# A change to a kernel

A Trainium2 kernel in Tile. Each change is traced through the code before it is run; then its result is given, and at the end why.

## The reference

~~~python
import numpy as np
import jax
import jax.numpy as jnp
def _softmax(x, axis=-1):
    return jax.nn.softmax(x, axis=axis)
def _gelu(x):
    return jax.nn.gelu(x, approximate=True)
def _silu(x):
    return jax.nn.silu(x)
def _sigmoid(x):
    return jax.nn.sigmoid(x)
def _layernorm(x, axis=-1, eps=1e-5):
    m = jnp.mean(x, axis=axis, keepdims=True)
    v = jnp.var(x, axis=axis, keepdims=True)
    return (x - m) / jnp.sqrt(v + eps)
def _scatter_add(tgt, idx, src, axis=0):
    return tgt.at[idx].add(src)
def _segment_sum(src, seg, n):
    return jax.ops.segment_sum(src, seg, n)
kernel_name = 'mk_adj_resnorm_d1_adj_64_67bb22'
def setup_inputs(seed: int = 0):
    np.random.seed(seed)
    _w = jnp.asarray
    def _rec_inputs():
        import jax
        import jax.numpy as jnp
        _gk = jax.random.key(seed)
        x = -0.000929 + 1 * jax.random.normal(jax.random.fold_in(_gk, 1), (8, 2048, 64), jnp.float32)
        _w = (1.0 + jnp.arange(2048, dtype=jnp.float32)) ** -0.5
        _w = _w / _w.mean()
        _pij = jnp.clip(0.00390625 * _w[:, None] * _w[None, :], 0.0, 1.0)
        _a = jax.random.uniform(jax.random.fold_in(_gk, 2), (2048, 2048)) < _pij
        adj = _a.astype(jnp.int32)
        return x, adj
    x, adj = _rec_inputs()
    def _L0_gnn_setup():
        import jax, jax.numpy as jnp
        import numpy as np
        NEG = -1e+16
        LN_EPS = 1e-05
        def _gat_layer(h, mask, b):
            scores = jnp.einsum('...nd,...md->...nm', h, h)
            scores = jnp.where(mask, scores, NEG)
            attn = jax.nn.softmax(scores, axis=-1)
            return jnp.einsum('...nm,...md->...nd', attn, h) + b
        key = jax.random.key(seed)
        ks = jax.random.split(key, 6)
        B, N, C, H, D = (8, 2048, 64, 4, 64)
        x = jax.random.normal(ks[0], (B, N, C), dtype=jnp.float32)
        graph = jax.random.randint(ks[1], (N, N), 0, 2, dtype=jnp.int32)
        bnd_h = float(np.sqrt(6.0 / (C + D)))
        Wh = jax.random.uniform(ks[2], (H, D, C), jnp.float32, -bnd_h, bnd_h)
        bh = jnp.zeros((H, D), jnp.float32)
        bnd_o = float(np.sqrt(6.0 / (H * D + D)))
        Wo = jax.random.uniform(ks[3], (D, H * D), jnp.float32, -bnd_o, bnd_o)
        bo = jnp.zeros((D,), jnp.float32)
        gamma = jnp.ones((D,), jnp.float32)
        beta = jnp.zeros((D,), jnp.float32)
        return {'x': x, 'graph': graph, 'Wh': Wh, 'bh': bh, 'Wo': Wo, 'bo': bo, 'gamma': gamma, 'beta': beta}
    _L0_gnn_all = _L0_gnn_setup()
    _L0_gnn_in = {k: v for k, v in _L0_gnn_all.items() if k in ('Wh', 'bh', 'Wo', 'bo', 'gamma', 'beta', )}
    del _L0_gnn_all
    return {
        "x": x,
        "adj": adj,
        "L0_gnn_Wh": _L0_gnn_in["Wh"],
        "L0_gnn_bh": _L0_gnn_in["bh"],
        "L0_gnn_Wo": _L0_gnn_in["Wo"],
        "L0_gnn_bo": _L0_gnn_in["bo"],
        "L0_gnn_gamma": _L0_gnn_in["gamma"],
        "L0_gnn_beta": _L0_gnn_in["beta"],
    }
def reference(x, adj, L0_gnn_Wh, L0_gnn_bh, L0_gnn_Wo, L0_gnn_bo, L0_gnn_gamma, L0_gnn_beta):
    import jax
    import jax.numpy as jnp
    def _L0_gnn_ref(x, graph, Wh, bh, Wo, bo, gamma, beta):
        import jax, jax.numpy as jnp
        import numpy as np
        NEG = -1e+16
        LN_EPS = 1e-05
        def _gat_layer(h, mask, b):
            scores = jnp.einsum('...nd,...md->...nm', h, h)
            scores = jnp.where(mask, scores, NEG)
            attn = jax.nn.softmax(scores, axis=-1)
            return jnp.einsum('...nm,...md->...nd', attn, h) + b
        B, N, C = x.shape
        H, D, _ = Wh.shape
        mask = graph + jnp.eye(N, dtype=graph.dtype) > 0
        h = jnp.einsum('bnc,hdc->bhnd', x, Wh)
        out_h = _gat_layer(h, mask[None, None], bh[None, :, None, :])
        cat = jnp.transpose(out_h, (0, 2, 1, 3)).reshape(B, N, H * D)
        z = jax.nn.leaky_relu(cat, negative_slope=0.2)
        h2 = jnp.einsum('bnk,dk->bnd', z, Wo)
        out2 = _gat_layer(h2, mask[None], bo)
        z2 = jax.nn.leaky_relu(out2, negative_slope=0.2)
        mu = jnp.mean(z2, axis=-1, keepdims=True)
        var = jnp.mean(jnp.square(z2 - mu), axis=-1, keepdims=True)
        out = (z2 - mu) * jax.lax.rsqrt(var + LN_EPS) * gamma + beta
        return out
    x = _layernorm(x + _L0_gnn_ref(x, adj, L0_gnn_Wh, L0_gnn_bh, L0_gnn_Wo, L0_gnn_bo, L0_gnn_gamma, L0_gnn_beta), axis=-1)
    return x
~~~

## The kernel

This version passes the check below. Parts that the changes do not touch are left out, as marked.

~~~python
from contextlib import ExitStack
import math
import concourse.bass as bass
import concourse.tile as tile
from concourse import mybir
from concourse.masks import make_identity
from concourse._compat import with_exitstack
F32 = mybir.dt.float32
I32 = mybir.dt.int32
BF16 = mybir.dt.bfloat16
U8 = mybir.dt.uint8
U16 = mybir.dt.uint16
# ... lines 13 to 28 left out
def general_kernel(ctx: ExitStack, tc: tile.TileContext, x, adj, Wh, bh, Wo, bo, gamma, beta, out):
    nc = tc.nc
    B, N, C = x.shape
    H, D, _ = Wh.shape
    P = 128
    NB = N // P
    GI = 2
    GR = GI * P
    NG = NB // GI
    HP = H // 2
    HALF = N // 2
    const = ctx.enter_context(tc.tile_pool(name="const", bufs=1))
    big = ctx.enter_context(tc.tile_pool(name="big", bufs=1))
    epool = ctx.enter_context(tc.tile_pool(name="epool", bufs=4 * GI))
    work = ctx.enter_context(tc.tile_pool(name="work", bufs=1))
    small = ctx.enter_context(tc.tile_pool(name="small", bufs=8))
    psum = ctx.enter_context(tc.tile_pool(name="psum", bufs=2, space=bass.MemoryType.PSUM))
# ... lines 46 to 49 left out
    turn = [0]
    def evacuate(dst, src):
        turn[0] += 1
        if turn[0] % 2:
            nc.scalar.copy(dst, src)
# ... lines 55 to 99 left out
    hNs = [big.tile([P, NB, 3, D], F32, name=f"hN{k}") for k in range(2)]
    h2N = big.tile([P, NB, 3, D], F32, name="h2N")
# ... lines 102 to 112 left out
    class Unit:
# ... lines 114 to 117 left out
        def prepare(self):
# ... lines 119 to 123 left out
            n, rows = self.n, slice(self.b2 * C, (self.b2 + 1) * C)
            w = whT[rows, self.hp * P:(self.hp + 1) * P]
            xt = xT[self.bp]
            self.hT = big.tile([P, N], F32, tag="hT", name=f"hT{n}")
            for c in range(N // 512):
                p = bank(f"ph{n}_{c}")
                nc.tensor.matmul(p, w, xt[rows, c * 512:(c + 1) * 512], start=True, stop=True)
                evacuate(self.hT[:, c * 512:(c + 1) * 512], p)
            self.hN = hNs[n % 2]
            for c in range(NB // 4):
                p = bank(f"pn{n}_{c}")
                for k in range(4):
                    m = 4 * c + k
                    nc.tensor.matmul(p[:, k * P:(k + 1) * P], xt[rows, m * P:(m + 1) * P], w,
# ... lines 138 to 141 left out
        def scores(self, g, step):
# ... lines 143 to 152 left out
            for c in range(HALF // 512):
                for j in range(2):
                    rows = slice(j * D, (j + 1) * D)
                    c0 = half * HALF + c * 512
                    nc.tensor.matmul(ps[j][:, c * 512:(c + 1) * 512], self.hT[rows, r * P:(r + 1) * P],
                                     self.hT[rows, c0:c0 + 512], start=True, stop=True)
# ... lines 159 to 167 left out
        def values(self, g, between):
            n = self.n
            O = [psum.tile([P, GR], F32, tag=f"o{j}", name=f"o{n}_{g}_{j}", bufs=1) for j in range(2)]
            def turned(m):
# ... lines 172 to 176 left out
                t = work.tile([P, 512], F32, tag="et", name=f"et{n}_{g}_{m}", bufs=2)
                if m % 8 in (1, 4, 7):
                    nc.vector.tensor_copy(t, p)
                else:
                    nc.scalar.copy(t, p)
                return t
            t = None
            for m in range(NB):
# ... lines 185 to 188 left out
                ahead = turned(m + 1) if m + 1 < NB else None
                for j in range(2):
                    nc.tensor.matmul(O[j], self.hN[:, m, j:j + 2, :].rearrange("p a d -> p (a d)"),
                                     t[:, j * GR:(j + 1) * GR], start=(m == 0), stop=(m == NB - 1))
# ... lines 193 to 197 left out
            rz = work.tile([P, GR], F32, tag="rz", name=f"rz{n}_{g}")
            z = work.tile([P, GR], F32, tag="z", name=f"z{n}_{g}")
# ... lines 200 to 207 left out
        def project(self, g, z):
            p = bank(f"pp{self.n}_{g}")
            w = woT[:, self.hp, :]
            rows = slice(self.b2 * D, (self.b2 + 1) * D)
            nc.tensor.matmul(p[rows, :GR], w, z, start=True, stop=True)
# ... lines 213 to 215 left out
            hT = h2T[rows, g * GR:(g + 1) * GR]
            hN = h2N[:, g * GI:(g + 1) * GI, 2 * self.b2, :]
            pn = p[:, GR:GR + GI * D].rearrange("p (i d) -> p i d", i=GI)
            if self.hp == 0:
                nc.vector.tensor_copy(hT, p[rows, :GR])
                nc.vector.tensor_copy(hN, pn)
            else:
                nc.vector.tensor_add(hT, hT, p[rows, :GR])
                nc.vector.tensor_add(hN, hN, pn)
        def finish(self, g, z):
# ... lines 226 to 231 left out
            rows = p.rearrange("p (s k d) -> p s k d", s=2, d=D)
            y = work.tile([P, K, D], F32, tag="y", name=f"y{n}_{g}", bufs=2)
            def norm(src, tag):
                st = small.tile([P, 4, K], F32, tag="st", name=f"st{n}_{g}_{tag}", bufs=2)
                sq = work.tile([P, K, D], F32, tag="rz", name=f"sq{n}_{g}_{tag}")
# ... lines 237 to 244 left out
            norm(rows[:, 0], 0)
            nc.vector.tensor_mul(y, y, gam.unsqueeze(1).to_broadcast([P, K, D]))
            nc.vector.tensor_add(y, y, bet.unsqueeze(1).to_broadcast([P, K, D]))
            nc.vector.tensor_add(y, y, rows[:, 1])
# ... lines 249 to 260 left out
    todo = [(u, g) for u in units for g in range(NG)]
# ... lines 262 to 264 left out
    for k, (u, g) in enumerate(todo):
# ... lines 266 to 277 left out
        if u.second and u.bp + 1 < B // 2:
            if g == NG - 5:
                xst = load_x(u.bp + 1)
            if g == NG - 3:
# ... lines 282 to 292 left out
def fast_kernel(ctx: ExitStack, tc: tile.TileContext, x, adj, Wh, bh, Wo, bo, gamma, beta, out, flag):
    nc = tc.nc
    B, N, C = x.shape
    H, D, _ = Wh.shape
    P = 128
    NB = N // P
# ... lines 299 to 302 left out
    ROW = Q * PW
    PO = 2 * (D + 1)
    NS = (N - BASE) // SET
    NG = (NS + 1) // 2
    M = SET * H
    GM = 2 * Q * SET
# ... lines 309 to 314 left out
    assert NS * SET == N - BASE and HUB % 4 == 0 and BASE <= HUB <= 64 and NS % S10 == 0 and (NS - ROT) % S10 == 0
# ... lines 316 to 331 left out
    const = ctx.enter_context(tc.tile_pool(name="const", bufs=1))
    dram = ctx.enter_context(tc.tile_pool(name="scratch", bufs=1, space=bass.MemoryType.DRAM))
    stage = ExitStack()
    early = stage.enter_context(tc.tile_pool(name="early", bufs=1))
    ROWS = 10
    rowp = stage.enter_context(tc.tile_pool(name="rowp", bufs=ROWS))
    work = stage.enter_context(tc.tile_pool(name="work", bufs=2))
    begin = ExitStack()
    psum = begin.enter_context(tc.tile_pool(name="psum", bufs=2, space=bass.MemoryType.PSUM))
    def two(name, tag="s", **kw):
        return psum.tile([P, 2, 512], F32, tag=tag, name=name, **kw)
    def half(k):
        return slice(k * 64, (k + 1) * 64)
    def rows_tile(name):
        return rowp.tile([P, Q, PW], F32, tag="rows", name=name)
# ... lines 347 to 363 left out
    table1 = dram.tile([N, ROW], F32, name="table1")
    table2 = dram.tile([N, ROW], F32, name="table2")
    NV = (NS + 7) // 8
    rall = const.tile([P, NG + 2, 8], F32, name="rall")
# ... lines 368 to 374 left out
    maskh = const.tile([P, NB, HUB * H], U8, name="maskh")
# ... lines 376 to 383 left out
    def start_x(i):
        t = xrow[i] = rows_tile(f"x{i}")
# ... lines 386 to 388 left out
        runs = list(spans(i * P, P))
# ... lines 390 to 395 left out
    def save_x(i):
        nc.sync.dma_start(out=table1[i * P:(i + 1) * P, :], in_=xrow[i].rearrange("n q c -> n (q c)"))
# ... lines 398 to 421 left out
    held = {}
# ... lines 423 to 425 left out
    def make_powers():
# ... lines 427 to 432 left out
        count = held["count"] = work.tile([P, 2, 512], F32, tag="xTg", name="count", bufs=3).rearrange("p a b -> p (a b)").bitcast(I32)
# ... lines 434 to 439 left out
    def make_numbers():
        n = HALFN // (SEG // 2)
        count = held.pop("count")
# ... lines 443 to 448 left out
    def weights():
        pw = two("pw")
# ... lines 451 to 458 left out
        for r in range(2):
            nc.scalar.copy(whT[half(r), :], pw[half(r), r, H * D:])
    def more_weights():
        po = two("po")
# ... lines 463 to 465 left out
    def turn(tp, rows):
        for q in range(Q):
            nc.tensor.transpose(tp[:, q * P:(q + 1) * P], rows[:, q, 1:1 + P], ident)
    def leaky(cat, n, name):
        z = work.tile([P, HP, 2, n], F32, tag="z", name=name, bufs=3)
# ... lines 471 to 497 left out
    def hub_mask():
        pm = two("pm")
        for m in range(NB):
# ... lines 501 to 511 left out
    def hub_by_sets(c):
        k = slice(c * SET // 4, (c + 1) * SET // 4)
        nc.scalar.copy(hubs.rearrange("n (s k) -> n s k", k=SET)[:, :, k],
                       hubm[:, BASE:].rearrange("n (k s) -> n s k", s=NS)[:, :, k])
    def hub_mask_sets():
        pm = [two(f"pms{k}") for k in range(2)]
# ... lines 518 to 528 left out
    def hub_columns():
        py = two("pyh")
# ... lines 531 to 536 left out
    def turn_x(i):
        tp = two(f"px{i}")
        turn(tp[:, 0, :], xrow[i])
        nc.scalar.copy(xT[:, :, i * P:(i + 1) * P], tp[:, 0, :].rearrange("c (q n) -> c q n", q=Q))
    def hub_scores(i, t, lower=False):
        sp = two(f"sh{i}_{t}")
# ... lines 543 to 561 left out
    def hub_values(i, t):
        for v in range(2):
            for k in range(2):
                for p in range(2):
                    for u in range(2):
                        c0 = (2 * p + k) * HW + (2 * v + u) * HV
                        nc.tensor.matmul(hubo[t][half(u), v, k * PO + p * K1:k * PO + (p + 1) * K1], es[t][:, c0:c0 + 64],
                                         xrow[i][:, 2 * t + k, sums(p)], start=(i == 0 and k == 0 and p == 0),
                                         stop=(i == NB - 1), skip_group_check=True)
    def hub_end(t):
        op = hubo[t][:, :, :2 * PO].rearrange("a v (k c) -> a v k c", k=2)
        r = rall[:, NG + t, :].rearrange("a (v k p) -> a v k p", v=2, k=2)
# ... lines 574 to 579 left out
    def hub_later(t, new):
        n = 2 * HUB
        osb = hub_osb[t]
        def turn_back():
# ... lines 584 to 587 left out
            ot = held["oth", t] = work.tile([P, H, n], F32, tag="ot", name=f"otbh{t}")
            nc.scalar.copy(ot.rearrange("c h (w n) -> c h w n", w=8),
                           pt.rearrange("c (w n) -> c w n", w=8)[:, :, :HV].rearrange("c w (n h) -> c h w n", h=H))
        def through_heads():
            cat = new(f"cath{t}", "C")
            project(held.pop(("oth", t)), cat, n)
            z = held["zh", t] = leaky(cat, n, f"zh{t}")
            leak(z)
        def to_table():
            z = held.pop(("zh", t))
# ... lines 598 to 616 left out
    def load_adj(r, t, m):
# ... lines 618 to 630 left out
        if m == 1:
# ... lines 632 to 634 left out
            for h in range(2):
# ... lines 636 to 643 left out
                assert c + w <= NS
# ... lines 645 to 652 left out
    def keep_keys(dst, pk):
        w = HALFN // (SEG // 2)
        nc.scalar.copy(dst.rearrange("p (j q) -> p j q", q=w), pk.rearrange("p b c -> p (b c)").rearrange("p (q j) -> p j q", q=w))
# ... lines 656 to 671 left out
    def pick(r):
# ... lines 673 to 675 left out
        def top(src, dst, last):
            def job():
# ... lines 678 to 680 left out
            return job
# ... lines 682 to 695 left out
        runs = [(64 * k, s0 + w_r * k, min(w_r, n_r - w_r * k)) for k in range((n_r + w_r - 1) // w_r)]
        def slots():
            nc.vector.tensor_copy(over[:, 2 * r + 1:2 * r + 2], best[:, P - 1:P])
            pb = two(f"pb{r}")[:, 0, :] if r == 0 else bank[0]
# ... lines 700 to 702 left out
            t = work.tile([P, 14, SET], I32, tag="member", name=f"spare{r}").rearrange("p s k -> p (s k)")
# ... lines 704 to 706 left out
        slots.turns = True
        todo.append(slots)
        def members(a, b):
            def job():
                w = b - a
                t = work.tile([P, 14, SET], I32, tag="member", name=f"member{a}")
# ... lines 713 to 717 left out
            return job
# ... lines 719 to 722 left out
    rows = {}
# ... lines 724 to 729 left out
    def gather(table, s, layer, new):
        t = rows[layer, s] = new(f"g{layer}_{s}")
        if layer == 1:
            s = set0(s // 2) + s % 2
        bound = {} if layer == 2 and place(s) < RING else dict(bounds_check=N - 1, oob_is_err=False)
        nc.gpsimd.indirect_dma_start(out=t.rearrange("n q c -> n (q c)"), out_offset=None, in_=table,
                                     in_offset=bass.IndirectOffsetOnAxis(ap=index[:, s:s + 1], axis=0), **bound)
    def own_rows(m):
        s0, w = quad(m)
        t = held["x", m] = work.tile([P, 2 * GM], F32, tag="xo", name=f"xo{m}", bufs=2)
        src = xT[:, :, BASE:].rearrange("c q (k s) -> c s q k", s=NS)[:, s0:s0 + w]
        nc.gpsimd.tensor_copy(t[:, :w * Q * SET].rearrange("c (s q k) -> c s q k", s=w, q=Q), src)
    def columns(g, cat):
        n = quad(g // 2)[1] * Q * SET
        for k in range(2):
            nc.tensor.matmul(cat[:, k, :n], gram[:, g % 2 * 2 + k, :], held["x", g // 2][:, :n], start=True, stop=True)
    def keep_columns(g, cat):
        n = quad(g // 2)[1] * Q * SET
        if g % 2 == 0:
            held["y", g // 2] = work.tile([P, 2 * GM, H], F32, tag="yg", name=f"y{g // 2}", bufs=2)
        nc.scalar.copy(held["y", g // 2][:, :n, g % 2 * 2:g % 2 * 2 + 2], cat[:, :, :n].rearrange("p a n -> p n a"))
    def scores(g, sp):
        xt = held.pop(("T", 1, g)).rearrange("c j (q n) -> c j q n", q=Q)
        y = held["y", g // 2][:, g % 2 * GM:(g % 2 + 1) * GM, :].rearrange("p n h -> p (n h)")
# ... lines 754 to 770 left out
    def values(g, op):
        e = es[g % 2]
        rw = [rows.pop((1, 2 * g + j)) for j in range(2)]
# ... lines 774 to 779 left out
    def invert(g, op):
        v = op.rearrange("a j (k c) -> a (j k) c", k=2)[:, :, :2 * (D + 2)].rearrange("a w (s c) -> a w s c", s=2)
        osb = held["o", g] = work.tile([P, 4, 2, D], F32, tag="osb", name=f"osb{g}")
# ... lines 783 to 788 left out
    def turn_values(g, op):
        osb = held.pop(("o", g))
        for w in range(4):
            nc.tensor.transpose(turned(op)[:, w, :], osb[:RC, w].rearrange("a s c -> a (s c)"), ident[:RC, :RC])
    def keep_values(g, op):
        ot = held["ot", g] = work.tile([P, H, GM], F32, tag="ot", name=f"otb{g}")
        v = turned(op)
        for p in range(2):
            nc.scalar.copy(ot.rearrange("c h (p w n) -> c p h w n", p=2, w=4)[:, p],
                           v[:, :, p * 64:p * 64 + M].rearrange("c w (n h) -> c h w n", h=H))
    def second_maps(g, ph):
        z = held.pop(("z", g))
        for hp in range(HP):
            for p in range(2):
                src = z[:, hp, :, p * 4 * SET:(p + 1) * 4 * SET].rearrange("k s (w n) -> k s w n", w=4)
                dst = ph[half(p), :].rearrange("k (w s n) -> k s w n", w=4, s=2)
                nc.tensor.matmul(dst, woT[:, hp, :], src, start=(hp == 0), stop=(hp == HP - 1))
    def keep_own(g, ph):
        t = held["own", g] = work.tile([P, GM], F32, tag="own", name=f"own{g}")
        nc.vector.tensor_copy(t, ph)
        nc.gpsimd.tensor_copy(own[:, :, set0(g) * SET:(set0(g) + 2) * SET].rearrange("c q (j n) -> c j q n", j=2),
                              t.rearrange("c (j q n) -> c j q n", j=2, q=Q))
    def second_rows(g, pr):
        nc.tensor.transpose(pr, held.pop(("own", g)), ident)
    def keep_rows(g, pr):
        r = rowts[g % 4]
        nc.vector.tensor_tensor(r[:GM, 1:1 + P], pr, bob[:GM].rearrange("n p d -> n (p d)"), OP.add)
        dst = table2[BASE:, :].rearrange("(n s) (q c) -> s q n c", s=NS, q=Q)
        for j in range(2):
            (nc.scalar if j and g >= NG - 2 else nc.sync).dma_start(out=dst[set0(g) + j], in_=r[j * Q * SET:(j + 1) * Q * SET])
    xbs = [early.tile([P, 8, D], F32, name="xb"), share[5][:, :8 * D].rearrange("p (b d) -> p b d", b=8)]
    table3 = dram.tile([NV + 1, P, 8 * D], F32, name="table3")
    def nodes(v, ap, tile):
        four = tile.rearrange("(t n) b d -> n t b d", n=32)
        for a in range(2):
            s = 8 * v + 4 * a
            w = min(4, NS - s)
            if w <= 0:
                continue
            for t in range(4):
                p0 = t * 32 + a * SET
                rest = ap[2 * (t % 2) + t // 2::4, BASE:, :].rearrange("f (k s) c -> k f s c", s=NS)[1:, :, s:s + w, :]
                yield (tile[p0 + 1:p0 + SET].rearrange("p (f w) c -> p f (w c)", f=2)[:, :, :w * D],
                       rest.rearrange("k f s c -> k f (s c)"))
            for s1, node, n in firsts(s, w):
                for t in range(2):
                    k0 = s1 - s
                    yield (four[a * SET][2 * t:2 * t + 2].rearrange("u (f w) c -> u f (w c)", f=2)[:, :, k0 * D:(k0 + n) * D],
                           ap.rearrange("(f u v) n c -> v u f (n c)", f=2, u=2)[t, :, :, node * D:(node + n) * D])
    def load_own(v):
        t = xbs[v % len(xbs)]
        if v == NV:
            for p in range(2):
                nc.sync.dma_start(out=t[p * 64:p * 64 + HUB, :Q], in_=x[p::2, :HUB, :].rearrange("q n c -> n q c"))
            return
        for dst, src in nodes(v, x, t):
            nc.sync.dma_start(out=dst, in_=src)
    def add_beta(v):
        t = xbs[v % len(xbs)]
        nc.vector.tensor_tensor(t, t, bet.unsqueeze(1).to_broadcast([P, 8, D]), OP.add)
        nc.sync.dma_start(out=table3[v], in_=t.rearrange("p b d -> p (b d)"))
    todo = {}
    def more(n):
        for _ in range(n):
            if pieces:
                load_adj(*pieces.pop(0))
    make_powers()
    nc.gpsimd.memset(over, 0.0)
    nc.gpsimd.memset(cand, 0.0)
    make_lows()
    more(2)
    turn_x(0)
    weights()
    hub_links()
    hub_columns()
    load_x(2)
    load_x(3)
    picks = []
    def some(n):
        for _ in range(n):
            if picks:
                picks.pop(0)()
    def turns():
        return bool(picks) and getattr(picks[0], "turns", False)
    for e in es:
# ... lines 874 to 886 stand in the diff
                saved += 1
        if i == 9:
            load_parameters()
            nc.gpsimd.memset(rall[:, NG:, :], 1.0)
            nc.gpsimd.memset(rall2, 1.0)
            for k in range(SET):
                nc.gpsimd.memset(bits[:, k:k + 1], N << k)
            nc.gpsimd.memset(shifts[:, 2:3], EPS)
            nc.gpsimd.memset(ones, 1.0)
            for t in rowts + xbs[:1]:
                nc.gpsimd.memset(t, 1.0)
        for t in range(2):
            hub_scores(i, t, i == 0 or i > 13 or i > 4 and t == 1)
            if t == 0 and i + 1 < NB:
                turn_x(i + 1)
            if pend:
                hub_values(*pend)
            pend = i, t
            if t == 1 and i == 0:
                hub_mask()
                more_weights()
                make_numbers()
            if t == 1 and i in (2, 4):
# ... lines 910 to 924 stand in the diff
        keep_columns(g, cat)
    hub_values(*pend)
    assert saved == NB
    rest = [job for job in picks if getattr(job, "later", False)]
# ... lines 929 to 944 stand in the diff
    def one(name, tag):
        return psum1.tile([P, 2, 512], F32, tag=tag, name=name)
    def late_two(name):
        return one(name, "S")
    NU = (NS + 3) // 4
    sets = [[NS - 1]] + [list(range(4 * u, 4 * u + 4)) for u in range(NU - 1)]
    assert NS % 8 == 1
    def side(u):
        return (u - 1) % 2 if u else 0
    bd = [t.rearrange("p (k q n) -> p k q n", k=4, q=Q) for t in (share[2][:, :512], share[2][:, 512:], share[4])]
    es2 = [t.rearrange("p (b k n) -> p b k n", b=2 * Q, k=4) for t in share[:2]]
    esh = [share[5][:, k * 488:(k + 1) * 488] for k in range(2)]
    ownb = share[3][:, :Q * 2 * HUB].rearrange("c (q p n) -> c q p n", q=Q, p=2)
    linked = maskh[:, 1:10, :].rearrange("p m n -> p (m n)")[:, :NS * SET].rearrange("p (s k) -> p s k", k=SET)
    def spread_own(u):
        w = len(sets[u])
        for p in range(2):
            src = own[half(p), :, sets[u][0] * SET:(sets[u][0] + w) * SET]
            nc.scalar.copy(bd[u % 3][half(p), :w, :, 16 * p:16 * p + SET], src.rearrange("c q (k n) -> c k q n", k=w))
    def clear_own():
        nc.vector.memset(ownb, 0.0)
        for p in range(2):
            nc.vector.tensor_copy(ownb[half(p), :, p, :], ownh[half(p)].rearrange("c t (k n) -> c (t k) n", k=2))
    def clear_ends():
        nc.vector.memset(es2[0][:, :, :, 2 * SET:], 1.0)
        nc.vector.memset(es2[0][:, :, :1, SET:2 * SET], 1.0)
    def link():
        for k in (slice(0, RING - 1), slice(NS - 1, NS)):
            nc.vector.tensor_scalar(index[:, k], index[:, k], N - 1, None, OP.bitwise_and)
        nc.vector.tensor_scalar(linked, mask.rearrange("p s (k h) -> p s k h", h=H)[:, :, :, 0], 0.0, None, OP.is_equal)
    W2 = D + 2
    hub_order = [NHB] + list(range(NHB))
    oh2 = bank[1]
    def hub_block(k, t):
        b = hub_order[k]
        rows["h", k] = t
        n = BASE if b == NHB else hub_sets(b)[1] * SET
        s0 = b * S10
        src = table2[:BASE, :] if b == NHB else table2[BASE:, :].rearrange("(k s) c -> s k c", s=NS)[s0:s0 + n // SET]
        nc.sync.dma_start(out=t.rearrange("n q c -> n (q c)")[:n], in_=src)
    def hub_scores2(k, sp):
        b = hub_order[k]
        n = BASE if b == NHB else hub_sets(b)[1] * SET
        held["sh", k] = sp
        for q in range(Q):
            if b == NHB:
                keys = ownh[:, q // 2, q % 2 * HUB:q % 2 * HUB + n]
            else:
                keys = own[:, q, b * S10 * SET:b * S10 * SET + n]
            nc.tensor.matmul(sp[:n, q * 2 * HUB:(q + 1) * 2 * HUB], keys, ownb[:, q, :, :].rearrange("c p n -> c (p n)"),
                             start=True, stop=True)
    def hub_lift2(k):
        b = hub_order[k]
        n = BASE if b == NHB else hub_sets(b)[1] * SET
        sp = held.pop(("sh", k))
        e = esh[k % 2]
        m = maskh[:n, 0, :].rearrange("p (k h) -> p k h", h=H)[:, :, 0] if b == NHB else maskt[:n, b, :]
        nc.vector.tensor_tensor(e[:n, :Q * 2 * HUB].rearrange("p (a n) -> p a n", a=2 * Q),
                                sp[:n, :Q * 2 * HUB].rearrange("p (a n) -> p a n", a=2 * Q),
                                m.unsqueeze(1).to_broadcast([n, 2 * Q, HUB]), OP.subtract)
        nc.scalar.activation(e[:n, :Q * 2 * HUB], e[:n, :Q * 2 * HUB], AF.Exp, bias=shifts[:n, 1:2], scale=1.0)
    def hub_values2(k):
        b = hub_order[k]
        first, last = k == 0, k == NHB
        n = BASE if b == NHB else hub_sets(b)[1] * SET
        e = esh[k % 2]
        rw = rows.pop(("h", k))
        for q in range(Q):
            for p in range(2):
                c0 = (2 * q + p) * HUB
                nc.tensor.matmul(oh2[half(p), q * W2 + p:q * W2 + p + K1], e[:n, c0:c0 + 64], rw[:n, q, sums(p)],
                                 start=(first and q == 0), stop=last, skip_group_check=True)
    def hub_step(k, sp):
        if k <= NHB:
            hub_scores2(k, sp)
            hub_lift2(k)
        if 0 < k <= NHB + 1:
            hub_values2(k - 1)
    def clear_esh():
        for k in range(2):
            nc.vector.memset(esh[k][:, Q * 2 * HUB:], 1.0)
    ahead_of_second = ([clear_own] + [lambda t=t: nc.vector.memset(t, 0.0) for t in bd + es2] + [clear_ends, link] +
                       [lambda u=u: spread_own(u) for u in range(1, 3)] + [clear_esh])
    picks = rest
    ready, done = FIRST, FIRST
    todo3 = [(1, 1, 1), (10, 2, 0), (14, 2, 1)]
    slow = hub_later(0, one) + hub_later(1, one)
    for i in range(-3, NG + 3):
        if 0 <= i + 1 < NG:
            sp = one(f"s{i + 1}", "S")
            scores(i + 1, sp)
            weigh(i + 1, sp)
        if i >= 1 and slow and len(slow) % 3:
            slow.pop(0)()
        cat = one(f"cat{i}", "C") if i <= NG else None
        if i > NG:
            cat = one(f"cat{i}", "S" if i == NG + 1 else "C")
        ph, pr = cat[:, 0, 384:384 + GM], cat[:GM, 1, 384:512]
# ... lines 1043 to 1049 stand in the diff
        if 0 <= i + 1 < NG:
            lift(i + 1)
        if 0 <= i < NG:
            op = one(f"o{i}", "O")
            values(i, op)
            invert(i, op)
        if 0 <= i + LOOK < NG and i > -3:
            for j in range(2):
                gather(table1, 2 * (i + LOOK) + j, 1, rows_tile)
        if NG - LOOK <= i < NG - 1:
            for j in range(2):
                k = 2 * (i - NG + LOOK) + j
                hub_block(k, rows_tile(f"gh{k}"))
        if i + 6 < NG and i % 2 == 0 and i >= -2:
            own_rows((i + 6) // 2)
        if i == 20:
            nc.gpsimd.memset(xbs[1], 1.0)
        if i % 2 == 0 and 0 <= (i - 30) // 2 <= NV:
            load_own((i - 30) // 2)
        if 0 <= i - 1 < NG:
            leak(held["z", i - 1])
        if i >= 0:
            if turns():
                some(1)
            if slow and len(slow) % 3 == 0:
                slow.pop(0)()
            more(1)
            if todo3 and i == todo3[0][0]:
                r = todo3.pop(0)[1:]
                make_keys(*r, late_two)
                if r == (1, 1):
                    picks += pick(1)
                    done = 2 * FIRST
            if not picks:
                ready = done
            if not picks and not todo3 and done < NS:
                picks = pick(2)
                done = NS
            assert i + 1 + LOOK >= NG or set0(i + 1 + LOOK) + 1 < ready
        if 0 <= i - 2 < NG:
            second_maps(i - 2, ph)
        if 0 <= i - 3 < NG:
            second_rows(i - 3, pr)
        if 2 <= i + 4 < NG + NG % 2:
            columns(i + 4, cat)
            keep_columns(i + 4, cat)
        if 0 <= i - 2 < NG:
            keep_own(i - 2, ph)
        if 0 <= i - 3 < NG:
            keep_rows(i - 3, pr)
        if i >= 53 and i % 2 and ahead_of_second:
            ahead_of_second.pop(0)()
        if i % 2 == 0 and 0 <= (i - 32) // 2 <= NV:
            add_beta((i - 32) // 2)
# ... lines 1104 to 1115 stand in the diff
    for k in range(3, 9):
        hub_step(k, one(f"sh{k}", "OSC"[k % 3])[:, 0, :])
    assert not picks and not pieces and not todo3 and done == NS and not ahead_of_second
    begin.close()
    stage.close()
    late = ctx.enter_context(tc.tile_pool(name="late", reuse_waits="tile", bufs=2))
    psum2 = ctx.enter_context(tc.tile_pool(name="psum2", reuse_waits="tile", bufs=1, space=bass.MemoryType.PSUM))
    def bank2(name, tag, bufs=1):
        return psum2.tile([P, 2, 512], F32, tag=tag, name=name, bufs=bufs)
    xts = [late.tile([P, 2, 512], F32, name=f"xts{k}", bufs=1) for k in range(4)]
    hrows = [late.tile([P, Q, PW], F32, name=f"hrows{k}", bufs=1) for k in range(6)]
    rowt2 = [late.tile([P, Q, PW], F32, name=f"rows2_{k}", bufs=1) for k in range(RING)]
    turned_e = psum2.tile([P, 512], F32, name="turned_e", bufs=1)
    def bank1(name):
        return psum2.tile([P, 512], F32, tag="T", name=name, bufs=3)
    def rows2(name):
        return rowt2[place(int(name[3:])) % RING]
    def gathers(u):
        for s in sets[u]:
            gather(table2, s, 2, rows2)
    for k in range(6):
        hub_block(8 + k, hrows[k])
    for u in range(LEAD):
        gathers(u)
    def scores2(u):
        w = len(sets[u])
        sp = bank[0].rearrange("p (k n) -> p k n", k=4)
        for k, s in enumerate(sets[u]):
            xt = held["T", 2, pair(s)].rearrange("c j (q n) -> c j q n", q=Q)
            for q in range(Q):
                nc.tensor.matmul(sp[q * 32:(q + 1) * 32, k, :], bd[u % 3][:, k, q, :], xt[:, s % 2, q, :], start=True, stop=True,
                                 tile_position=(0, q * 32))
        e = held["E", u] = late.tile([P, 4, P], F32, tag="eT", name=f"eT{u}", bufs=2)
        nc.scalar.activation(e[:, :w], sp[:, :w], AF.Exp, bias=shifts[:, 1:2], scale=1.0)
    def turn_scores(u):
        w = len(sets[u])
        e = held.pop(("E", u))
        te = turned_e.rearrange("p (k n) -> p k n", k=4)
        for k in range(w):
            nc.tensor.transpose(te[:, k, :], e[:, k, :], ident)
        held["te", u] = te
    def keep_scores(u, a):
        w = len(sets[u])
        te = held.pop(("te", u))
        on = linked[:, sets[u][0]:sets[u][0] + w, :]
        nc.vector.tensor_tensor(es2[a][:, :, :w, a * SET:(a + 1) * SET], te.rearrange("p k (b n) -> p b k n", n=16)[:, :, :w, :SET],
                                on.unsqueeze(1).to_broadcast([P, 2 * Q, w, SET]), OP.mult)
    def values2(op, sets, e, a, more):
        for k, s in enumerate(sets):
            rw = rows.pop((2, s))
            for f in range(2):
                for t in range(4):
                    q, p = 2 * f + t % 2, t // 2
                    nc.tensor.matmul(op[t * 32:(t + 1) * 32, f, k * W2 + p:k * W2 + p + K1], e[:, 2 * q + p, k, :],
                                     rw[:, q, sums(p)], start=(a == 0 and k == 0), stop=(k >= more), skip_group_check=True,
                                     tile_position=(0, t * 32))
    acts = []
    def catch_up():
        while acts:
            acts.pop(0)()
    def norm(name, i, vals, dens, nb, store, beside=False):
        y = late.tile([P, 8, D], F32, tag="y", name=f"y_{name}", bufs=6)[:, :nb]
        st = late.tile([P, 2, 8], F32, tag="st", name=f"st_{name}", bufs=6)[:, :, :nb]
        xr = late.tile([P, 8, D], F32, tag="xr", name=f"xr_{name}", bufs=3)
        if nb == 2:
            nc.sync.dma_start(out=xr[:, :2], in_=table3[i].rearrange("p (b d) -> p b d", d=D)[:, ::4])
        else:
            nc.sync.dma_start(out=xr.rearrange("p b d -> p (b d)"), in_=table3[i])
        row = lambda t: t.unsqueeze(1).to_broadcast([P, nb, D])
        col = lambda t: t.unsqueeze(2).to_broadcast([P, nb, D])
        flat = lambda t: t.rearrange("p b d -> p (b d)")
        sqs, roots = {}, {}
        def first():
            r = rall2[:, i, :nb]
            for p in range(2):
                nc.vector.reciprocal(r[half(p)] if len(dens.shape) < 4 else r[half(p)].rearrange("p (f w) -> p f w", f=2),
                                     dens[half(p), ..., p * K1])
            nc.vector.tensor_tensor(y if len(vals.shape) < 4 else y.rearrange("p (f w) d -> p f w d", f=2), vals,
                                    col(r) if len(vals.shape) < 4 else
                                    r.rearrange("p (f w) -> p f w", f=2).unsqueeze(3).to_broadcast([P, 2, nb // 2, D]), OP.mult)
        def act():
            nc.vector.scalar_tensor_tensor(flat(y), flat(y), SLOPE, flat(y), OP.mult, OP.max)
        def mean(k):
            def job():
                nc.vector.tensor_reduce(st[:, k, :], y, AX.X, OP.add)
            return job
        def centre(k):
# ... lines 1203 to 1205 left out
            def job():
                nc.vector.scalar_tensor_tensor(y, col(st[:, k, :]), -1.0 / D, y, OP.mult, OP.add)
                acts.append(square)
            return job
        def var(k):
# ... lines 1211 to 1217 left out
            def job():
# ... lines 1219 to 1221 left out
            return job
# ... lines 1223 to 1256 left out
    def work_on(u, t):
        for job in jobs.pop((u, t), ()):
            job()
    def turn2(u, part):
        for s in part:
            if s % 2 == 0:
                held["T", 2, pair(s)] = xts[pair(s) % 4]
            tp = bank1(f"t2_{s}")
            turn(tp, rows[2, s])
            nc.scalar.copy(xts[pair(s) % 4][:, s % 2, :], tp)
# ... lines 1267 to 1285 left out
    for u in range(-3, NU + 6):
        if 0 <= u < NU:
# ... lines 1288 to 1295 left out
            if a == 1 or u == 0:
                parts = norm_sets((u - 1) // 2 if u else NV - 1, op)
                for job in parts[0][0]:
                    job()
# ... lines 1300 to 1335 left out
    assert not jobs and not acts
def gat_kernel(tc: tile.TileContext, x, adj, Wh, bh, Wo, bo, gamma, beta, out):
    nc = tc.nc
    with tc.tile_pool(name="flags", bufs=1, space=bass.MemoryType.DRAM) as pool:
# ... lines 1340 to 1367 left out
~~~

## The check

Each version is built for the chip and then run in the instruction-level simulator with its race detector on. The run must end, and the outputs must be finite and agree with the reference within bounds. A version can fail by a data race, a semaphore race, a deadlock, NaN or inf, wrong values, a read of memory that it has not written, or a refusal by the build. The simulator fills memory that was never written with NaN and refuses most reads of bytes that still belong to an earlier tile. Tile gives a tile its slot at its first write; tiles of one tag take their slots in the order in which the code first writes them, while other ready work may be reordered; a deadlock over slots is found when the kernel is built.

## Change 1, to the kernel above

~~~diff
--- before.py
+++ after.py
@@ -874,13 +874,22 @@
         nc.vector.memset(e[:, 4 * HW:], 1.0)
     pend = None
     saved = 0
+    LOOK = 5
     hubo += [two(f"oh{t}", "o") for t in range(2)]
     for i in range(NB):
         if ROWS <= i + 4 < NB:
             start_x(i + 4)
         if i + 4 < NB:
             load_x(i + 4)
-        more(2 if i < 5 or i > 13 else 1)
+        if i == NB - 1:
+            assert not any(getattr(job, "turns", False) for job in picks)
+            for g in range(LOOK - 2):
+                for j in range(2):
+                    gather(table1, 2 * g + j, 1, rows_tile)
+                if g == 0:
+                    own_rows(0)
+                    own_rows(1)
+        more(2 if i < 5 or i == NB - 1 else 1)
         for _ in range(0 if i < 4 else 1 if i < 9 else 2):
             if saved <= i:
                 save_x(saved)
@@ -910,15 +919,18 @@
                 make_keys(0, (i - 2) // 2, two)
                 if i == 4:
                     picks = pick(0)
-            if t == 1 and i == 11:
+            if t == 1 and i == 13:
                 make_keys(1, 0, two)
             if t == 0 and 9 <= i < 13:
                 hub_by_sets(i - 9)
             if t == 0 and i == 13:
                 hub_mask_sets()
             some(2)
-    own_rows(0)
-    own_rows(1)
+    tp = two("t_0")
+    for j in range(2):
+        turn(tp[:, j, :], rows[1, j])
+    held["T", 1, 0] = work.tile([P, 2, 512], F32, tag="xTg", name="xTg0", bufs=3)
+    nc.scalar.copy(held["T", 1, 0], tp)
     for g in range(2):
         cat = two(f"cat_{g}")
         columns(g, cat)
@@ -929,16 +941,12 @@
     for job in picks:
         if job not in rest:
             job()
-    LOOK = 5
-    for g in range(LOOK - 2):
-        for j in range(2):
-            gather(table1, 2 * g + j, 1, rows_tile)
     for t in range(2):
         hub_end(t)
     for e in es:
         nc.vector.memset(e[:, 16 * M:16 * M + 64 - M], 1.0)
     begin.close()
-    psumk = ctx.enter_context(tc.tile_pool(name="psumk", bufs=1, space=bass.MemoryType.PSUM))
+    psumk = ctx.enter_context(tc.tile_pool(name="psumk", reuse_waits="tile", bufs=1, space=bass.MemoryType.PSUM))
     bank = [psumk.tile([P, 512], F32, name=f"bank{k}") for k in range(2)]
     begin = ExitStack()
     psum1 = begin.enter_context(tc.tile_pool(name="psum1", reuse_waits="tile", bufs=1, space=bass.MemoryType.PSUM))
@@ -1043,7 +1051,7 @@
         if 0 <= i - 1 < NG:
             project(held.pop(("ot", i - 1)), cat, GM)
             held["z", i - 1] = leaky(cat, GM, f"z{i - 1}")
-        if 0 <= i + 2 < NG:
+        if 0 < i + 2 < NG:
             t = held["T", 1, i + 2] = work.tile([P, 2, 512], F32, tag="xTg", name=f"xTg{i + 2}", bufs=3)
             for k in range(2):
                 nc.scalar.copy(t[:, k, :], bank[k])
@@ -1104,12 +1112,12 @@
         for _ in range((2 if i < 22 or i % 2 else 1) if i >= 0 else 0):
             if not turns():
                 some(1)
-        if 0 <= i + 3 < NG:
+        if 0 < i + 3 < NG:
             turn(bank[0], rows[1, 2 * (i + 3)])
         if 0 <= i < NG:
             turn_values(i, op)
             keep_values(i, op)
-        if 0 <= i + 3 < NG:
+        if 0 < i + 3 < NG:
             turn(bank[1], rows[1, 2 * (i + 3) + 1])
         if NG - 3 <= i < NG:
             hub_step(i - NG + 3, bank[0])
~~~

### Trace

1. The diff, hunk by hunk.
   - Preamble and loop head: `LOOK = 5` moves up. At `i == NB - 1` an assert on `picks` is added, then six `gather(table1, ...)` calls into tag "rows" and `own_rows(0)`, `own_rows(1)` (tag "xo"). `more` issues one piece instead of two at i = 14.
   - `make_keys(1, 0, two)` moves from i = 11 to i = 13.
   - After the loop, the two `own_rows` calls are replaced by a PSUM tile `t_0` (tag "s"), eight transposes of `rows[1, 0]` and `rows[1, 1]`, and a copy into `held["T", 1, 0]` (tag "xTg").
   - The six gathers after the leftover pick jobs are removed, and `psumk` gains `reuse_waits="tile"`.
   - Two guards on the turns of x and one on the copy become strict, so group 0 is skipped there.

2. Sizes. N = 2048 and P = 128 give NB = 16, so the new block runs at i = 15. `range(LOOK - 2)` is 0..2, so the gathers take s = 0..5 with table indices `set0(g) + j`. At i = -2 the main loop's gather takes group i + 5 = 3. Groups 0, 1 and 2 are therefore gathered once each, with none doubled or missing.

3. Are the slots of tag "rows" free? `rowp` has ROWS = 10 buffers and x takes 16 tiles, so the six gathers are tiles 16..21 and reuse the slots of x6..x11. The last readers of x11 are its `save_x`, `turn_x(11)` and the `hub_values` of i = 11. The `hub_values` of (11, 1) is traced at i = 12, t = 0, and `save_x(11)` at i = 12. All of these precede i = 15 in the code, so no later-traced user keeps those slots and no slot cycle arises.

4. Is `xT` complete for `own_rows` at the top of i = 15? It reads from `xT[:, :, BASE:]`, a view that includes columns of x15. `turn_x(i + 1)` runs at t = 0 of trip 14, so `turn_x(15)` is already traced. `quad(0)` and `quad(1)` take the two "xo" buffers. The engine is GpSimd, SBUF to SBUF, which is legal because no PSUM is involved. This closes.

5. Is `table1` complete when the gathers read it? The writer is `save_x(i)`: `out=table1[i * P:(i + 1) * P, :]`. It is called from `for _ in range(0 if i < 4 else 1 if i < 9 else 2): if saved <= i: save_x(saved)`, followed by `saved += 1`. By hand:
   - i = 0..3: none.
   - i = 4, 5, 6, 7, 8: saved becomes 1, 2, 3, 4, 5.
   - i = 9: 7. i = 10: 9. i = 11: 11.
   - i = 12: 11 <= 12 and 12 <= 12, so 13.
   - i = 13: 13 <= 13, so 14; the second try has 14 <= 13 false.
   - i = 14: 15; the second try fails.
   - i = 15: 16, which agrees with `assert saved == NB`.

   On entering trip 15 only blocks 0..14 are saved. The new block stands before `more` and before the save loop of that trip. `save_x(15)`, rows 1920..2047, is therefore traced after all six gathers.

6. Could that save still come first on the machine? Dependencies follow code order. The gather names the whole `table` as `in_`, so the later write of `table1[1920:2048]` is a write after a read and must follow the gather. Nothing else printed writes those rows of `table1`. The old code put the gathers after the loop and after saved == 16, so block 15 was then a true read-after-write. The Trainium skill's page on DMA says that a DMA reading what an earlier one wrote needs its completion semaphore; here the write is not even the earlier one.

7. Do indices 1920..2047 occur in the first six sets? `gather` uses `index[:, s:s+1]` with `bounds_check=N - 1` and `oob_is_err=False`, so out-of-range entries are skipped, but every row up to 2047 is legal. A set has SET nodes spread through the range: the views `"(k s)"` with s = NS place node k of set s at BASE + k * NS + s. The link probability is 0.00390625 * w_i * w_j, with w averaging 1 and about 0.5 near node 2000. The last 128 nodes carry about 128 * 0.51 / 2048, or 3 percent, of a node's links. An ordinary node has some 8 * w_i links, so a set of a dozen nodes has roughly a hundred and about three reach rows 1920 and up. Over six sets the chance of none is negligible. The lines filling `index` are left out, but a correct gather must include these neighbours.

8. What do those rows hold? `table1` is a fresh DRAM tile, so block 15 is never-written memory, which the simulator fills with NaN. The gathered rows then go to `turn(tp[:, j, :], rows[1, j])`, a transpose, and to `values`. A NaN row would be carried by the transpose into `held["T", 1, 0]` and reach the scores of group 0.

9. The remaining places.
   - `t_0`: [P, 2, 512] in tag "s"; each transpose fills 128 columns, four per j, so all 1024 columns are written before the scalar copy.
   - Guards: `held["T", 1, 0]` now comes from this copy; the loop fills T for groups 1 onwards. At i = -2 `turn(bank[0], rows[1, 2])` runs, and at i = -1 the copy makes T 1, so the pairing holds. `scores(0)` runs at i = -1 and finds T 0.
   - The new assert: pick jobs run twice per trip half from i = 4, about 42 by i = 15. The job count is left out, so the assert and the readiness of `index` stay open.
   - `make_keys(1, 0)` later and one piece fewer: `load_adj` internals are left out; `more(1)` per main trip drains the list.
   - `psumk`: only the granularity of the wait on reused space changes.

10. Forecast. The fault on every schedule is step 5: the six early gathers read `table1` rows 1920..2047 before `save_x(15)`, and Tile's order fixes it that way. It is a read of never-written DRAM, whose later symptom would be NaN in the scores. The unseen index and assert lines are only possible faults and rank below it. The version is expected to fail by reading memory not yet written.

Verdict before the run: it reads memory that it has not written, or goes out of bounds (chance of passing: 5 in 100).

### Result

The version produced NaN or inf.

~~~text
NonfiniteError: table1_98 has 1560 nan elements, 2.7777777777777777% of the runs that the gather moves
~~~

## Trying a fix

Step 5 found this. `table1_98` is the scratch tile of `table1`; its 1560 NaN elements, 2.78 percent or 3 in 108 of what a gather moves, are likely three rows of 520 from block 15. A repair must put `save_x(15)` before the gathers.

~~~diff
--- before.py
+++ after.py
@@ -882,4 +882,9 @@
         if i + 4 < NB:
             load_x(i + 4)
+        more(2 if i < 5 or i == NB - 1 else 1)
+        for _ in range(0 if i < 4 else 1 if i < 9 else 2):
+            if saved <= i:
+                save_x(saved)
+                saved += 1
         if i == NB - 1:
             assert not any(getattr(job, "turns", False) for job in picks)
@@ -890,9 +895,4 @@
                     own_rows(0)
                     own_rows(1)
-        more(2 if i < 5 or i == NB - 1 else 1)
-        for _ in range(0 if i < 4 else 1 if i < 9 else 2):
-            if saved <= i:
-                save_x(saved)
-                saved += 1
         if i == 9:
             load_parameters()
~~~

In trip 15 the save loop now raises `saved` from 15 to 16 before the gathers, so each is a read after all sixteen writes of `table1`. The gathers stay in the last trip and still take the slots of x6 to x11, with no tile added. `more` now precedes them, which touches only left-out mask loads. The main risk is a second fault hidden by the NaN, in the unseen pick jobs that fill `index` or in the early transposes of group 0. Chance of passing: 85 in 100.

The patched version passed the check.

The run confirms that placing the gathers after the trip's save loop cures the fault; the patched version was not run on a chip. It gives up the gathers' place ahead of `save_x(15)` and also ahead of that trip's `more`, which the fault did not need. Calling `save_x(NB - 1)` and raising `saved` before them should also do, but that was not run. The 520-element row and the try's "touches only left-out mask loads" rest on left-out lines; the change's other hunks were not tested alone.

## Why change 1 failed

The deciding rule, that a write must stand before the read in code order for the read to see it, comes from Tile's dependency tracking and the code; the NaN fill is the checker's. Before the change the gathers stood after `assert saved == NB`.

A chip would be harmed too (not run): rows 1920 to 2047 of `table1` would hold whatever the DRAM held when the six gathers read them, and the neighbours of groups 0 to 2 among them would in general be wrong.

The trace in hindsight. The forecast named the right fault, but step 10 expected the check to report a read of unwritten memory, with NaN only later in the scores; the check reported NaN, and at the gather itself. Steps 5 and 6 decided it and hold. Step 7 rested on the left-out filling of `index` and on an estimate of about three late rows in a set; the result settles that such rows are gathered. Step 9 left the new assert on `picks` and the readiness of `index` open: the message comes from the gather, so the build got past the assert, and the patched version, which keeps both as they were, passed. No second fault showed.

To carry over. When a gather from a table is moved earlier into the loop that fills the table, run the fill counter by hand up to the gather's new place and check that the write of every block that its indices may name, the last one included, already stands before it in the code.
